# A change to a kernel

A Trainium2 kernel in raw Bass. Each change is traced through the code before it is run; then its result is given, and at the end why.

## The inputs

From the reference program:

~~~python
kernel_name = 'mk_gnn_preln_d4_gnn_r32_34ef06'
~~~

The reference program's inputs, by name, type and shape:

~~~text
x: float32 [3125, 256]
src: int32 [53125]
dst: int32 [53125]
edge_attr_4: float32 [53125, 4]
edge_attr_64: float32 [53125, 64]
L0_gnn_gamma: float32 [256]
L0_gnn_beta: float32 [256]
L0_gnn_W1: float32 [256, 256]
L0_gnn_a_src1: float32 [4, 64]
L0_gnn_a_dst1: float32 [4, 64]
L0_gnn_b1: float32 [256]
L0_gnn_W2: float32 [256, 256]
L0_gnn_a_src2: float32 [8, 32]
L0_gnn_a_dst2: float32 [8, 32]
L0_gnn_b2: float32 [256]
L0_gnn_Wu: float32 [512, 256]
L0_gnn_bu: float32 [256]
L1_gnn_mlp_w: float32 [5, 512, 256]
L1_gnn_mlp_b: float32 [5, 256]
L1_gnn_ew1: float32 [5, 1, 128]
L1_gnn_ew2: float32 [5, 3, 128]
L1_gnn_bn_g: float32 [5, 256]
L1_gnn_bn_b: float32 [5, 256]
L2_gnn_W: float32 [256, 256]
L2_gnn_b: float32 [256]
L3_gnn_W1: float32 [256, 576]
L3_gnn_b1: float32 [256]
L3_gnn_W2: float32 [256, 256]
L3_gnn_b2: float32 [256]
L3_gnn_W_ih: float32 [768, 256]
L3_gnn_b_ih: float32 [768]
L3_gnn_W_hh: float32 [768, 256]
L3_gnn_b_hh: float32 [768]
~~~

## The kernel

This version passes the check below. Parts that the changes do not touch are left out, as marked.

~~~python
from contextlib import ExitStack
import numpy as np
import concourse.bass as bass
from concourse import mybir
F32 = mybir.dt.float32
F16 = mybir.dt.float16
BF16 = mybir.dt.bfloat16
I32 = mybir.dt.int32
U32 = mybir.dt.uint32
ALU = mybir.AluOpType
ACT = mybir.ActivationFunctionType
AX = mybir.AxisListType
ET = mybir.EngineType
P = 128
N = 3125
NT = -(-N // P)
NP = NT * P
D = 256
E = 53125
CH = -(-E // P)
EP = CH * P
U = 4
GR = 128
NB = 4
S = GR * NB
GROUPS = S // U
CHX = CH + U
SL = 440
assert SL >= CH + NT - 1 and S >= CH + NT - 1 + NT * (U - 1) - (U - 1) and GROUPS % 4 == 0
KB = 4
KP = CH // KB
PARTS = ((0, 4), (4, 2), (6, 4), (10, 2))
BODY = 12
PRE = 32
PRE_PLAN, PRE_WEIGHTS = 3, 5
LATE_ROUNDS, LATE_ATT, LATE_UNI, LATE_NORM = 16, 4, 16, 16
LATE = -256.0
# ... lines 38 to 40 left out
HJ = 425
HP = E // HJ
HB = 17
HW = 16
HD = 512
HEAD = HD // HW + 1
SUMS = HW * HEAD
ROW = SUMS + 4
# ... lines 49 to 55 stand in the diff
EJ = EP // P
ENDS = 2
# ... lines 58 to 66 left out
PT = 5
LAG = 3
# ... lines 69 to 74 stand in the diff
class Order:
    def __init__(self, engine, semaphore):
        self.engine, self.semaphore, self.base, self.n = engine, semaphore, 0, 0
    def did(self, instruction):
        instruction.then_inc(self.semaphore, 1)
        self.n += 1
        return self.n
    def need(self, n):
        self.engine.wait_ge(self.semaphore, self.base + n)
    def link(self, instruction):
        self.need(self.did(instruction))
# ... lines 86 to 103 left out
    _, values = nc.values_load_multi_w_load_instructions(
        table[0:1, bass.ds(at, count)], engines=[engine], min_val=0, max_val=top,
        skip_runtime_bounds_check_because="the table is clamped to this range when it is made")
    return values
def program(nc, a, out):
    top = ExitStack()
    with top:
        def sb(name, shape, dt, ctx=top):
            return ctx.enter_context(nc.sbuf_tensor(name, shape, dt))
        def ps(name, shape, dt, ctx):
            return ctx.enter_context(nc.psum_tensor(name, shape, dt))
        def sem(name, over_stages=False):
            handle = nc.alloc_semaphore(name=name)
            (lasting if over_stages else of_stage).append(handle)
            return handle
# ... lines 119 to 129 left out
        iota_row = sb("iota_row", [P, P], F32)
        pidx = sb("pidx", [P, 1], F32)
        ident = sb("ident", [P, P], F32)
        ident16 = sb("ident16", [P, P], F16)
        lower = sb("lower", [P, P], F32)
        ones = sb("ones", [P, P], F32)
        iota_bf = sb("iota_bf", [P, P], BF16)
        ident_bf = sb("ident_bf", [P, P], BF16)
        deg = sb("deg", [P, NT], F32)
# ... lines 139 to 158 left out
        zeros = sb("zeros", [P, ZF], F16, early)
# ... lines 160 to 165 left out
        own_place = sb("own_place", [P, 2], F32, early)
        mask = sb("mask", [P, 2, 2 * P], BF16, early)
        place_pre = sb("place_pre", [P, PRE], I32, early)
        number_pre = sb("number_pre", [P, PRE], F16, early)
        src_raw = sb("src_raw", [KP, KB, P], I32, early)
        dst_raw = sb("dst_raw", [KP, KB, P], I32, early)
# ... lines 172 to 176 left out
        src_all = sb("src_all", [P, EJ], I32, early)
        edges_in = sem("edges_in", True)
        raw_in, placed, pre_ready = sem("raw_in", True), sem("placed", True), sem("pre_ready", True)
# ... lines 180 to 187 left out
        count_dram = dram("count_dram", [KD + TRASH, 1], F16)
        fold_dram = dram("fold_dram", [D, 3 * D], F32)
# ... lines 190 to 224 stand in the diff
                    nc.gpsimd.memset(blank[:, :, 0:ED + 1], 0).then_inc(blank_ready, 1)
                    nc.gpsimd.memset(blank[:, :, ED + 1:], -1).then_inc(blank_ready, 1)
                    nc.gpsimd.iota(iota_i[:], pattern=[[1, P]], base=0, channel_multiplier=0).then_inc(iota_made, 1)
# ... lines 228 to 235 stand in the diff
                    o.did(nc.vector.memset(ones[:], 1.0))
                    o.link(nc.vector.tensor_copy(pidx[:], pidx_i[:]))
                    o.did(nc.vector.tensor_scalar(ident[:], iota_row[:], pidx[:, 0:1], None, ALU.is_equal))
# ... lines 239 to 275 stand in the diff
                    pool.wait_ge(placed, c * 16)
                    pool.nop().then_inc(waits_passed, 1)
                nc.gpsimd.indirect_dma_start(
                    count_dram, bass.IndirectOffsetOnAxis(ap=place_pre[:, c:c + 1].bitcast(U32), axis=0),
                    number_pre[:, c:c + 1], None, compute_op=ALU.add).then_inc(placed, 16)
        def scatter_late(pool, first, last):
            for n in range(first, last):
                pool.wait_ge(late_made, 2 * n + 2)
                pool.wait_ge(placed, (CH - 2 * LATE_ROUNDS + 2 * n) * 16)
# ... lines 285 to 327 left out
                def _(dve):
                    made.extend(norm_vector(dve, name, source))
                @block.scalar
                def _(act):
                    norm_root(act, *made)
        def apply_tiles(source, target, ready):
            for t in range(NT):
                nc.scalar.activation(target[:, t, :], source[:, t, :], ACT.Relu, bias=shift[:, t:t + 1], scale=rstd[:, t:t + 1]).then_inc(ready, 1)
        with_acc = top.enter_context(ExitStack())
        acc = sb("acc", [P, NT, ROW], F32, with_acc)
# ... lines 338 to 344 left out
        with ExitStack() as ctx:
            col = sb("col", [NT, 8], F32, ctx)
            col_i = sb("col_i", [NT, 4], I32, ctx)
            chunks_bc = sb("chunks_bc", [NT, P], F32, ctx)
            first_bc = sb("first_bc", [NT, P], F32, ctx)
            tri_ex = sb("tri_ex", [NT, NT], F32, ctx)
# ... lines 351 to 368 left out
            key_row = sb("key_row", [KP, KB, P], F32, ctx)
            pen_row = sb("pen_row", [GR, NB, P], F32, ctx)
# ... lines 371 to 376 stand in the diff
            per_part = sb("per_part", [P, NT], F32, ctx)
            upper = sb("upper", [P, P], F32, ctx)
# ... lines 379 to 384 left out
            first_all = ps("c_first_all", [P, 512], F32, ctx)
            s_order, iotas_made, count_sums, counts_ready, steps_ready = (sem("c_" + x) for x in (
# ... lines 387 to 390 left out
            few = ps("few", [P, 512], F32, ctx)
            turned = [ps(f"turned{i}", [P, 512], F32, ctx) for i in range(4)]
            plan = sem("plan")
            pe_few, rows_in, table_out, table_in = sem("pe_few"), sem("rows_in"), sem("table_out"), sem("table_in")
            pre_in, key_ready, pen_out, turned_ready, turned_used = (
# ... lines 396 to 401 stand in the diff
                @block.gpsimd
                def _(pool):
# ... lines 404 to 409 stand in the diff
                                           (attrrow[:, b].rearrange("p e c -> p (e c)"), "attr4")):
                            table = a[name].rearrange("(c e) -> c e", c=CHX) if name != "attr4" else \
                                a[name].rearrange("(c e) f -> c (e f)", c=CHX)
# ... lines 413 to 426 stand in the diff
                    nc.tensor.matmul(few[0:GR, 96:96 + NT], first_bc[:, 0:GR], ident[0:NT, 0:NT], start=True, stop=True).then_inc(pe_few, 1)
                    n = 0
# ... lines 429 to 435 left out
                    nc.tensor.matmul(sums[0:NT, 32:33], per_part[:], ones[:, 0:1], start=True, stop=True).then_inc(count_sums, 1)
# ... lines 437 to 442 stand in the diff
                        pe.wait_ge(row_ready, 1 + n)
                        for b in range(NB):
                            t = nc.tensor.transpose(turned[n % 4][:, b * GR:(b + 1) * GR], rows[:, b, :], ident[0:GR, 0:GR])
                        t.then_inc(turned_ready, 1)
                        n += 1
                    for c in range(4):
                        pe.wait_ge(turned_used, n - 3)
                        for b in range(NB):
                            t = nc.tensor.transpose(turned[n % 4][:, b * GR:(b + 1) * GR], attrrow[:, b, :, c], ident[0:GR, 0:GR])
                        t.then_inc(turned_ready, 1)
# ... lines 453 to 458 stand in the diff
                    for n, (one, two) in enumerate((("a_src1", "a_src2"), ("a_dst1", "a_dst2"))):
# ... lines 460 to 474 left out
                @block.vector
# ... lines 476 to 493 stand in the diff
                    o.link(nc.vector.tensor_copy(col[:, 6:8], col_i[:, 2:4]))
                    o.did(TS(first_bc[:], ones[0:NT, :], col[:, 6:7], None, ALU.mult))
                    o.link(TT(col[:, CHUNKS:CHUNKS + 1], col[:, 7:8], col[:, 6:7], ALU.subtract))
# ... lines 497 to 500 left out
                    o.link(nc.vector.tensor_copy(col[:, CHUNKS:CHUNKS + 1], col_i[:, 1:2]))
                    o.link(TS(chunks_bc[:], ones[0:NT, :], col[:, CHUNKS:CHUNKS + 1], float(U), ALU.mult, ALU.mult))
# ... lines 503 to 509 stand in the diff
                    spread = [GR, NB, NT]
                    o.link(TT(sel[:], step_f[:].unsqueeze(2).broadcast_to(spread), incl_row[:].unsqueeze(1).broadcast_to(spread), ALU.is_ge))
# ... lines 512 to 517 left out
                    o.did(TS(tile_c[:], tile_f[:], float(NT - 1), None, ALU.min))
                    o.did(TS(tile_off[:], tile_f[:], float(P), None, ALU.mult))
# ... lines 520 to 532 stand in the diff
                    o.need(o.n)
                    pairs = [P, CH // 2, 2]
# ... lines 535 to 541 stand in the diff
                    dve.wait_ge(edges_in, 16)
                    s.link(TS(src_all[:], src_all[:], 7, None, ALU.logical_shift_right))
# ... lines 544 to 566 left out
                    TT(place_pre[:].rearrange("p (n c) -> p n c", c=2), pre_f[:].rearrange("p (n c) -> p n c", c=2),
                       own_place[:].unsqueeze(1).broadcast_to([P, PRE // 2, 2]), ALU.add).then_inc(pre_ready, 1)
# ... lines 569 to 571 left out
                    s.link(TS(tile_i[:], tile_i[:], 7, None, ALU.logical_shift_right))
                    s.link(nc.vector.tensor_copy(tile_n[:, 1:2], tile_i[:]))
# ... lines 574 to 579 stand in the diff
                    s.did(nc.vector.scalar_tensor_tensor(offset[:, 0:NT], sums[:, 64:64 + NT], float(P), offset[:, 0:NT], ALU.mult, ALU.add))
                    s.link(nc.vector.tensor_copy(tile_n[:, 2:3], sums[0:NT, 96:97]))
# ... lines 582 to 595 left out
                    dve.nop().then_inc(row_ready, 1)
                    targets = (src_step[:], dl_step[:], last_step[:]) + tuple(attr4_step[:, :, c] for c in range(4))
# ... lines 598 to 608 stand in the diff
                    act.dma_start(pre_rep, key_dram[0:PRE * P].rearrange("(t e) -> t e", e=4 * P).partition_broadcast(P)).then_inc(pre_in, 16)
                    norm_root(act, *norms[0])
                    apply_tiles(x_sb, h0, h0_ready)
                    norm_root(act, *norms[1])
        with ExitStack() as ctx:
# ... lines 614 to 627 left out
            with nc.Block() as block:
# ... lines 629 to 660 left out
                def _(pool):
                    scatter_early(pool, PRE_PLAN, PRE_WEIGHTS)
                @block.scalar
                def _(act):
                    act.wait_ge(dvar, 1)
                    nc.scalar.activation(dinv[:], dsmall[:, 1, :], ACT.Sqrt).then_inc(droot, 1)
                @block.tensor
                def _(pe):
                    pe.wait_ge(w_ready, 1)
                    for k in range(2):
                        nc.tensor.matmul(p_b[:, 0:HD], gb[:, k, 1:2], wall[:, k, 0:HD], start=(k == 0), stop=(k == 1))
                    for k in range(2):
                        m = nc.tensor.matmul(p_b[:, 512:512 + 2 * HW], gb[:, k, 1:2], wall[:, k, HD:], start=(k == 0), stop=(k == 1))
                    m.then_inc(bias_mm, 1)
                    pe.wait_ge(bias_sb, 2)
                    nc.tensor.matmul(p_h[0][:], ones[0:1, :], bw[:, 0:HD], start=True, stop=True)
                    nc.tensor.matmul(p_s[0][:], ones[0:1, :], bw[:, HD:], start=True, stop=True).then_inc(bias_rep, 1)
# ... lines 678 to 682 left out
            with nc.Block() as block:
                @block.gpsimd
                def _(pool):
                    scatter_early(pool, PRE_WEIGHTS, PRE // 2)
                @block.scalar
                def _(act):
                    for t in range(NT):
                        if t >= 2:
                            act.wait_ge(zT_ps, t - 1)
                        nc.scalar.activation(zs[:, t % 2, :], h0[:, t, :], ACT.Identity, bias=shift[:, t:t + 1],
                                             scale=rstd[:, t:t + 1]).then_inc(z_ready, 1)
# ... lines 694 to 731 left out
                def _(sp):
                    for t in range(NT):
                        sp.wait_ge(score_out, t + 1)
                        sp.dma_start(att_dram[t * P:(t + 1) * P, :], acc[:, t, :]).then_inc(rows_out, 16)
                    sp.wait_ge(rows_out, 16 * NT)
# ... lines 737 to 759 left out
        with ExitStack() as ctx:
# ... lines 761 to 763 left out
            with ExitStack() as inner:
                idx = [sb(f"idx{r}", [P, U], I32, inner) for r in range(4)]
                rows = [sb(f"rows{r}", [P, U, ROW], F32, inner) for r in range(4)]
# ... lines 767 to 785 left out
                scale = [sb(f"scale{q}", [P, HW], F32, inner) for q in range(2)]
# ... lines 787 to 799 left out
                def heads(ap):
# ... lines 801 to 803 left out
                with nc.Block() as block:
                    @block.sync
                    def _(sp):
                        def work(g, k, i):
# ... lines 808 to 817 left out
                            sp.dma_start(key_rep[q][:, 0:n, :].rearrange("p u e -> p (u e)"),
                                         key_dram[bass.ds(i * (BODY * P) + (PRE + first) * P, n * P)].partition_broadcast(P)).then_inc(rep_in[q], 16)
# ... lines 820 to 824 left out
                    def _(act):
# ... lines 826 to 832 left out
                        def edge_hot(g, r):
# ... lines 834 to 841 left out
                            nc.scalar.activation(hot[r][:], away[:], ACT.Relu, bias=1.0, scale=-1.0).then_inc(hot_ready, 1)
                        def node_hot(g, q, n):
# ... lines 844 to 846 left out
                            nc.scalar.activation(apart[:], dl_rep[q][:], ACT.Abs, bias=pidx[:, 0:1], scale=-1.0).then_inc(apart_ready, 1)
                            act.wait_ge(apart_ready, g + 1)
                            nc.scalar.activation(hotT[:], apart[:], ACT.Relu, bias=1.0, scale=-1.0).then_inc(hotT_ready, 1)
                        def rescale(g, q):
                            act.wait_ge(fall_ready, g + 1)
                            nc.scalar.activation(scale[q][:], fall[q][:], ACT.Exp).then_inc(scale_ready, 1)
# ... lines 853 to 883 left out
                    def _(pool):
                        def gather(r, u):
                            nc.gpsimd.indirect_dma_start(
                                rows[r][:, u, :], None, att_dram,
                                bass.IndirectOffsetOnAxis(ap=idx[r][:, u:u + 1].bitcast(U32), axis=0)).then_inc(rows_in[r], 16)
# ... lines 889 to 927 left out
                    def _(pe):
                        def turn(g):
# ... lines 930 to 933 left out
                            nc.tensor.transpose(p_in[:], scores[:], ident[:]).then_inc(turned_in, 1)
# ... lines 935 to 965 left out
                        def keep_clock(k, n, fresh=False):
                            for i in range(n):
                                nc.tensor.matmul(p_out[k % 2][:, i % 2, 272:], ident_bf[:], mask[:, 1, 0:240], start=fresh, stop=True,
                                                 skip_group_check=True)
# ... lines 970 to 1001 left out
                    def _(dve):
# ... lines 1003 to 1018 left out
                        def run_ends(g):
# ... lines 1020 to 1022 left out
                            TT(rhs[:, :, 0:HW], p_run[:], last_step[:, grp].unsqueeze(2).broadcast_to([P, U, HW]), ALU.mult).then_inc(rhs_ready, 1)
# ... lines 1024 to 1036 left out
                        def falls(g, q, tile):
                            TT(fall[q][:], flat(tab[:, bass.ds(tile, 1), HW:]), best[:], ALU.subtract).then_inc(fall_ready, 1)
# ... lines 1039 to 1041 left out
                        def alike(g, k, i, n, late):
# ... lines 1043 to 1047 left out
                            one = STT(same[:, n, :], key_rep[k % 2][:, n // 2 * 2:n // 2 * 2 + 2, :].rearrange("p u e -> p (u e)"),
                                      column(key_raw, i * BODY + (PRE + first + n)), mask[:, n % 2, :], ALU.is_equal, ALU.mult,
                                      accum_out=number[k][:, n:n + 1])
# ... lines 1051 to 1058 left out
                        def at_place(k, i, late):
# ... lines 1060 to 1062 left out
                            if late and k == 2:
                                TT(place_late[:, bass.ds(i, 1), :], place_f[:, 1:2, :], own_place[:].unsqueeze(1), ALU.add).then_inc(late_made, 1)
# ... lines 1065 to 1178 left out
            with ExitStack() as inner:
# ... lines 1180 to 1199 left out
                with nc.Block() as block:
                    @block.sync
                    def _(sp):
# ... lines 1203 to 1207 left out
                        for piece, row in enumerate((FEAT, FEAT_LO)):
                            sp.dma_start(count_dram[row * NP:(row + 4) * NP, :].rearrange("(q p) o -> q (p o)", p=P), feat[:, piece, :]).then_inc(feat_out, 16)
# ... lines 1210 to 1214 left out
                    def _(pool):
                        scatter_late(pool, LATE_ATT, LATE_UNI)
                    @block.vector
                    def _(dve):
# ... lines 1219 to 1223 left out
                        TT(feat_rest[:], p_feat[:], feat[:, 0, :], ALU.subtract).then_inc(feat_low, 1)
# ... lines 1225 to 1277 left out
                    def _(pe):
                        nc.tensor.transpose(p_feat[:], F_sb[:].rearrange("p c t -> p (c t)"), ident[:]).then_inc(feat_turned, 1)
# ... lines 1280 to 1314 left out
        with ExitStack() as ctx:
# ... lines 1316 to 1346 left out
            with nc.Block() as block:
                @block.scalar
                def _(act):
                    apply_tiles(x_sb, h1, s_applied)
                @block.gpsimd
                def _(pool):
                    scatter_late(pool, LATE_NORM, LATE_ROUNDS)
                    pool.wait_ge(placed, CH * 16)
                @block.sync
                def _(sp):
                    sp.wait_ge(s_in, 16 * 13)
                    sp.wait_ge(feat_out, 32)
                @block.tensor
                def _(pe):
                    for t in range(NT):
                        if t >= 2:
                            pe.wait_ge(s_taken, t - 1)
                        pe.wait_ge(s_applied, t + 1)
                        for m in range(2):
                            k = nc.tensor.transpose(p_turn[t % 2][:, m, :], h1[:, t, m * P:(m + 1) * P], ident[:])
                        k.then_inc(s_turned, 1)
                @block.vector
                def _(dve):
                    nc.vector.memset(bn_rs[:, 1, :], 1.0)
                    nc.vector.memset(bn_rs[:, 2, :], 0.0)
                    for t in range(NT):
                        dve.wait_ge(s_turned, t + 1)
                        nc.vector.tensor_copy(hT[:, :, t * P:(t + 1) * P], p_turn[t % 2][:]).then_inc(s_taken, 1)
# ... lines 1375 to 1431 left out
            with nc.Block() as block:
# ... lines 1433 to 1500 left out
                def _(act):
                    act.nop().then_inc(new_ready, 2)
                    def take_new(l, c):
                        act.wait_ge(news, l * (2 * NC) + c * 2 + 2)
                        for m in range(2):
                            act.wait_ge(new_taken, l * (2 * NC) + c * 2 + m + 3)
                            act.nop().then_inc(waits_passed, 1)
                            nc.scalar.activation(hT[:, m, bass.ds(c * W, W)], node_sum[m][:], ACT.Relu,
                                                 bias=bn_tab[:, bass.ds(l, 1), 0, m]).then_inc(new_ready, 1)
                    def norm_piece(piece):
                        own = slice(piece * PT * P, min((piece + 1) * PT * P, FEAT))
                        for m in range(2):
                            r = nc.scalar.activation(hT[:, m, own], hT[:, m, own], ACT.Relu, bias=bn_rs[:, 2, m:m + 1],
                                                     scale=bn_rs[:, 1, m:m + 1])
                        r.then_inc(scaled, 1)
                    with act.Fori(0, LAYERS) as l:
                        act.wait_ge(scales_ready, l + 1)
                        norm_piece(0)
                        for t in range(NT + 1):
# ... lines 1520 to 1525 left out
                            if t < NT:
                                act.wait_ge(turned, l * NT + t + 1)
                                nc.scalar.activation(parts[:, t, :, 0, :], p_turn[t % 2][:], ACT.Copy, scale=dinv[:, t:t + 1]).then_inc(high_ready, 1)
# ... lines 1529 to 1588 left out
                def _(pe):
                    for t in range(NT):
                        if t >= 2:
                            pe.wait_ge(s_taken, NT + t - 1)
                        for m in range(2):
                            k = nc.tensor.transpose(p_turn[t % 2][:, m, :], hT[:, m, t * P:(t + 1) * P], ident[:])
                        k.then_inc(s_turned, 1)
                @block.vector
                def _(dve):
                    for t in range(NT):
                        dve.wait_ge(s_turned, NT + t + 1)
                        nc.vector.tensor_tensor(x_sb[:, t, :].rearrange("p (m d) -> p m d", m=2), x_sb[:, t, :].rearrange("p (m d) -> p m d", m=2),
                                                p_turn[t % 2][:], ALU.add).then_inc(s_taken, 1)
        end_stage()
        with ExitStack() as ctx:
# ... lines 1604 to 1609 left out
            rows = [sb(f"g_rows{q}", [P, NP], F16, ctx) for q in range(2)]
# ... lines 1611 to 1633 left out
                def _(sp):
                    sp.dma_start(gw[:], a["L2_W"].rearrange("(k p) d -> p k d", k=2)).then_inc(g_in, 16)
                    sp.dma_start(g_brow[:], a["L2_b"].partition_broadcast(P)).then_inc(g_in, 16)
                    for t in range(2):
                        load_rows(sp, t, t)
                    for t in range(4):
                        load_turned(sp, t, t)
# ... lines 1641 to 1661 left out
                def _(act):
                    apply_tiles(x_sb, hx, applied)
                    for t in range(NT + 1):
                        if t < NT:
                            act.wait_ge(hw_ready, t + 1)
                            nc.scalar.copy(hw_parts[:, t, 0, :], hx[:, t, :]).then_inc(high_ready, 1)
                        if t > 0:
                            act.wait_ge(rest_ready, t)
                            nc.scalar.mul(hw_parts[:, t - 1, 1, :], rest[(t - 1) % 2][:], LO).then_inc(low_ready, 1)
# ... lines 1671 to 1696 left out
                def _(sp):
                    def load_over(t, q):
                        sp.wait_ge(counted, t + 1)
                        sp.nop().then_inc(waits_passed, 1)
                        load_rows(sp, t, q % 2)
                        sp.wait_ge(conv_ready, t - 3)
                        sp.nop().then_inc(waits_passed, 1)
                        load_turned(sp, t, q)
                    for t in (2, 3):
                        sp.wait_ge(counted, t + 1)
                        load_rows(sp, t, t % 2)
                    with sp.Fori(1, NT // 4) as i:
                        for q in range(4):
                            load_over(i * 4 + q, q)
                    load_over(NT - 1, 0)
                @block.tensor
                def _(pe):
                    def work(t, q, i):
                        pe.wait_ge(rowsT_in[q], i * 16 + 16)
                        pe.wait_ge(x_added, t + 1)
                        for k in range(NT):
                            m = nc.tensor.matmul(p_conv[q % 2][:].rearrange("p n d -> p (n d)"), rowsT[q][:, k, :],
                                                 hw_parts[:, k].rearrange("p n d -> p (n d)"), start=(k == 0), stop=(k == NT - 1))
                        m.then_inc(conv_ready, 1)
                    source_tiles(pe, work)
                    work(NT - 1, 0, NT // 4)
# ... lines 1723 to 1796 left out
                        def _(pool):
                            nc.gpsimd.memset(agg_sum[:], 0.0).then_inc(w_zero, 1)
# ... lines 1799 to 2087 left out
                def _(sp):
                    sp.dma_start(wh[:], a["m_W_hhT"].rearrange("(k p) d -> p k d", k=2)).then_inc(u_in, 16)
                    for name, row in (("m_b_ih", bi), ("m_b_hh", bh)):
                        sp.dma_start(row[:], a[name].partition_broadcast(P)).then_inc(u_in, 16)
                    sp.wait_ge(fold_out, 32)
                    sp.dma_start(wi[:], fold_dram.rearrange("(k p) d -> p k d", k=2)).then_inc(u_in, 16)
                    sp.dma_start(b2[:], fold_bias_dram.partition_broadcast(P)).then_inc(u_in, 16)
                @block.gpsimd
                def _(pool):
                    def store(t, q, i):
                        pool.wait_ge(rows_ready, t + 1)
                        pool.nop().then_inc(waits_passed, 1)
                        pool.dma_start(out[bass.ds(t * P, P), :], x_sb[:, bass.ds(t, 1), :].rearrange("p o d -> p (o d)")).then_inc(stored, 16)
                    with pool.Fori(0, NT - 1) as t:
                        store(t, 0, 0)
                    pool.wait_ge(rows_ready, NT)
                    pool.dma_start(out[(NT - 1) * P:N, :], x_sb[0:N - (NT - 1) * P, NT - 1, :]).then_inc(stored, 16)
                    pool.wait_ge(stored, 16 * NT)
# ... lines 2106 to 2201 left out
def kernel(**inputs):
# ... lines 2203 to 2205 left out
    def padded(array, rows, fill=0):
        whole = np.full((rows,) + array.shape[1:], fill, array.dtype)
# ... lines 2208 to 2226 left out
~~~

## The check

Each version is built for the chip and then run in the instruction-level simulator with its race detector on. The run must end, and the outputs must be finite and agree with the reference within bounds. A version can fail by a data race, a semaphore race, a deadlock, NaN or inf, wrong values, a read of memory that it has not written, or a refusal by the build. The simulator fills memory that was never written with NaN and refuses most reads of bytes that still belong to an earlier tile.

## Change 1, to the kernel above

~~~diff
--- before.py
+++ after.py
@@ -49,7 +49,7 @@
 HALF = ROW // 2
 KD = NP * NP
 ZF = 4000
-PLAN_CHUNKS = 20
+PLAN_CHUNKS = 41
 ED = 64
 PADSRC, PADDST = NP - 1, 4095
 TRASH = 1024
@@ -69,6 +69,7 @@
 LO = 2048.0
 FEAT, FEAT_LO = NP - 64, NP - 32
 BLANK = 5
+BOUNDS = NT + 1
 assert HP * HJ == E and HJ % HB == 0
 assert EJ * P == EP and EJ % (2 * RJ) == 0 and EP - E <= P and SL % BLANK == 0 and PADSRC * NP + PADDST < KD + TRASH
 assert N <= FEAT and FEAT // P == NT - 1 and NP == NT * P
@@ -190,35 +191,20 @@
         fold_bias_dram = dram("fold_bias_dram", [3 * D], F32)
         fold_out = sem("fold_out", True)
         by_src = count_dram[0:KD, :].rearrange("(p n) o -> p (n o)", p=NP)
+        dst_in, x_in = sem("dst_in"), sem("x_in")
+        zeros_ready, zeros_out = sem("zeros_ready"), sem("zeros_out", True)
+        NZ = KD // (P * ZF)
         with ExitStack() as ctx:
             iota_i = sb("iota_i", [P, P], I32, ctx)
             pidx_i = sb("pidx_i", [P, 1], I32, ctx)
-            dst_i = sb("dst_i", [HP, HJ], I32, ctx)
-            lo_i = sb("lo_i", [HP, HJ], I32, ctx)
-            hi_i = sb("hi_i", [HP, HJ], I32, ctx)
-            lo_f = sb("lo_f", [HP, HJ], BF16, ctx)
-            hi_f = sb("hi_f", [HP, HJ], BF16, ctx)
-            lo_hot = sb("lo_hot", [HP, 2, HB, P], BF16, ctx)
-            hi_hot = sb("hi_hot", [HP, 2, HB, NT], BF16, ctx)
-            hist = ps("hist", [P, NT], F32, ctx)
-            dst_in, x_in, iota_made = sem("dst_in"), sem("x_in"), sem("iota_made")
-            count_order, hots_ready, hots_used = sem("count_order"), sem("hots_ready"), sem("hots_used")
-            zeros_ready, zeros_out, hist_zero = sem("zeros_ready"), sem("zeros_out", True), sem("hist_zero")
-            NZ = KD // (P * ZF)
+            iota_made, iota_order = sem("iota_made"), sem("iota_order")
             with nc.Block() as block:
                 @block.sync
                 def _(sp):
-                    sp.dma_start(dst_i[:], a["dst"][0:E].rearrange("(p j) -> p j", p=HP)).then_inc(dst_in, 16)
+                    for rows, name, there in ((dst_raw, "dst", dst_in), (src_raw, "src", raw_in)):
+                        sp.dma_start(rows[:], a[name][0:EP].rearrange("(b p e) -> p b e", b=KB, p=KP)).then_inc(there, 16)
+                    sp.dma_start(src_all[:], a["src"][0:EP].rearrange("(p j) -> p j", p=P)).then_inc(edges_in, 16)
                     sp.dma_start(x_sb[:], a["x"].rearrange("(t p) d -> p t d", p=P)).then_inc(x_in, 16)
-                    for rows, name in ((src_raw, "src"), (dst_raw, "dst")):
-                        sp.dma_start(rows[:], a[name][0:EP].rearrange("(b p e) -> p b e", b=KB, p=KP)).then_inc(raw_in, 16)
-                    sp.dma_start(src_all[:], a["src"][0:EP].rearrange("(p j) -> p j", p=P)).then_inc(edges_in, 16)
-                    sp.wait_ge(zeros_ready, 1)
-                    whole = count_dram[0:KD, :].rearrange("(z p f) o -> z p (f o)", z=NZ, p=P)
-                    with sp.Fori(0, NZ) as z:
-                        sp.dma_start(whole[bass.ds(z, 1)].rearrange("z p f -> (z p) f"), zeros[:]).then_inc(zeros_out, 16)
-                    sp.dma_start(count_dram[KD:KD + TRASH, :].rearrange("(p f) o -> p (f o)", p=P), zeros[:, 0:TRASH // P]).then_inc(zeros_out, 16)
-                    sp.wait_ge(x_in, 16)
                 @block.gpsimd
                 def _(pool):
                     nc.gpsimd.memset(zeros[:], 0.0).then_inc(zeros_ready, 1)
@@ -228,8 +214,7 @@
                     nc.gpsimd.iota(pidx_i[:], pattern=[[0, 1]], base=0, channel_multiplier=1).then_inc(iota_made, 1)
                 @block.vector
                 def _(dve):
-                    o = Order(dve, count_order)
-                    nc.vector.memset(hist[:], 0.0).then_inc(hist_zero, 1)
+                    o = Order(dve, iota_order)
                     dve.wait_ge(iota_made, 2)
                     o.did(nc.vector.tensor_copy(iota_row[:], iota_i[:]))
                     o.did(nc.vector.tensor_copy(iota_bf[:], iota_i[:]))
@@ -239,37 +224,7 @@
                     o.did(nc.vector.tensor_scalar(ident16[:], iota_row[:], pidx[:, 0:1], None, ALU.is_equal))
                     o.did(nc.vector.tensor_scalar(ident_bf[:], iota_row[:], pidx[:, 0:1], None, ALU.is_equal))
                     o.did(nc.vector.tensor_scalar(lower[:], iota_row[:], pidx[:, 0:1], None, ALU.is_lt))
-                    dve.wait_ge(dst_in, 16)
-                    o.did(nc.vector.tensor_scalar(lo_i[:], dst_i[:], P - 1, None, ALU.bitwise_and))
-                    o.link(nc.vector.tensor_scalar(hi_i[:], dst_i[:], 7, None, ALU.logical_shift_right))
-                    o.did(nc.vector.tensor_copy(lo_f[:], lo_i[:]))
-                    o.link(nc.vector.tensor_copy(hi_f[:], hi_i[:]))
-                    with dve.Fori(0, HJ // HB) as b:
-                        with_slot = bass.ds(b % 2, 1)
-                        dve.wait_ge(hots_used, b + 1)
-                        nc.vector.tensor_tensor(
-                            lo_hot[:, with_slot].rearrange("p o j n -> p (o j) n"),
-                            iota_bf[0:HP].unsqueeze(1).broadcast_to([HP, HB, P]),
-                            lo_f[:, bass.ds(b * HB, HB)].unsqueeze(2).broadcast_to([HP, HB, P]), ALU.is_equal)
-                        nc.vector.tensor_tensor(
-                            hi_hot[:, with_slot].rearrange("p o j n -> p (o j) n"),
-                            iota_bf[0:HP, 0:NT].unsqueeze(1).broadcast_to([HP, HB, NT]),
-                            hi_f[:, bass.ds(b * HB, HB)].unsqueeze(2).broadcast_to([HP, HB, NT]),
-                            ALU.is_equal).then_inc(hots_ready, 1)
-                    dve.wait_ge(hots_used, HJ // HB + 2)
-                    nc.vector.tensor_copy(deg[:], hist[:])
-                @block.tensor
-                def _(pe):
-                    pe.wait_ge(hist_zero, 1)
-                    pe.nop().then_inc(hots_used, 2)
-                    with pe.Fori(0, HJ // HB) as b:
-                        pe.wait_ge(hots_ready, b + 1)
-                        for j in range(HB):
-                            last = nc.tensor.matmul(
-                                hist[:], lo_hot[:, bass.ds(b % 2, 1), j, :].rearrange("p o n -> p (o n)"),
-                                hi_hot[:, bass.ds(b % 2, 1), j, :].rearrange("p o n -> p (o n)"),
-                                start=False, stop=True, skip_group_check=True)
-                        last.then_inc(hots_used, 1)
+                    o.need(o.n)
         def scatter_early(pool, first, last):
             for c in range(2 * first, 2 * last):
                 if c % 2 == 0:
@@ -371,6 +326,22 @@
             last_row = sb("last_row", [GR, NB, P], F32, ctx)
             pre_rep = acc[:, 0:PRE // 4, 0:4 * P]
             edge_i = sb("edge_i", [P, EJ], I32, ctx)
+            head_f = sb("head_f", [KP, KB], F32, ctx)
+            head_cross = acc[0:KP, 2 * PRE // 4 + 5, 0:CH].rearrange("p (b c) -> p b c", b=KB)
+            heads = acc[:, 2 * PRE // 4, 0:CH]
+            bound = sb("bound", [BOUNDS, 4], F32, ctx)
+            bound_i = sb("bound_i", [BOUNDS, 1], I32, ctx)
+            bound_row = sb("bound_row", [BOUNDS, P], I32, ctx)
+            bound_hot = sb("bound_hot", [BOUNDS, CH], BF16, ctx)
+            next_one = sb("next_one", [P, P], F32, ctx)
+            last_one = sb("last_one", [1, P], F32, ctx)
+            node_f = sb("node_f", [P, NT], F32, ctx)
+            node_half = sb("node_half", [P, NT], F32, ctx)
+            node_sign = acc[:, 2 * PRE // 4 + 1:2 * PRE // 4 + 5, 0:CH // 2].bitcast(BF16)
+            node_n = sb("node_n", [P, 3, NT], F32, ctx)
+            node_i = sb("node_i", [P, NT], I32, ctx)
+            node_rows = acc[:, PRE // 4:PRE // 4 + NT // 4 + 1, 0:4 * P].bitcast(I32)
+            node_start = sb("node_start", [P, NT + 1], F32, ctx)
             edge_f = sb("edge_f", [P, EJ], F32, ctx)
             in_tile = sb("in_tile", [P, 4, EJ], BF16, ctx)
             every = sb("every", [P, EJ], BF16, ctx)
@@ -396,6 +367,10 @@
                 sem("pre_in"), sem("key_ready"), sem("pen_out"), sem("turned_ready"), sem("turned_used"))
             steps_made = sem("steps_made")
             row_ready = sem("row_ready")
+            cross_ready, heads_there, heads_ready, signs, signs_ready = (
+                sem("c_" + x) for x in ("cross_ready", "heads_there", "heads_ready", "signs", "signs_ready"))
+            bound_ready, bound_in, tiles_ready, nodes_ready, nodes_in, starts_ready, next_there = (
+                sem("c_" + x) for x in ("bound_ready", "bound_in", "tiles_ready", "nodes_ready", "nodes_in", "starts_ready", "next_there"))
             COUNT, START, END, CHUNKS, FIRST, SOME = range(6)
             norms = []
             with nc.Block() as block:
@@ -404,6 +379,10 @@
                     nc.gpsimd.iota(step_i[:], pattern=[[GR, NB]], base=0, channel_multiplier=1).then_inc(steps_made, 1)
                     nc.gpsimd.iota(edge_i[:], pattern=[[1, EJ]], base=0, channel_multiplier=EJ).then_inc(iotas_made, 1)
                     nc.gpsimd.iota(iota_s[:], pattern=[[1, SL]], base=0, channel_multiplier=0).then_inc(iotas_made, 1)
+                    by_chunk = a["dst"].rearrange("(c e) -> c e", c=CHX)
+                    pool.wait_ge(bound_ready, 1)
+                    nc.gpsimd.indirect_dma_start(
+                        bound_row[:], None, by_chunk, bass.IndirectOffsetOnAxis(ap=bound_i[:, 0:1].bitcast(U32), axis=0)).then_inc(bound_in, 16)
                     pool.wait_ge(row_ready, 1)
                     for b in range(NB):
                         for rows, name in ((srcrow[:, b, :], "src"), (dstrow[:, b, :], "dst"),
@@ -413,14 +392,21 @@
                             nc.gpsimd.indirect_dma_start(
                                 rows, None, table, bass.IndirectOffsetOnAxis(ap=chunk_i[:, b:b + 1].bitcast(U32), axis=0)
                             ).then_inc(rows_in, 16)
+                    pool.wait_ge(nodes_ready, 1)
+                    for t in range(NT):
+                        nc.gpsimd.indirect_dma_start(
+                            node_rows[:, t // 4, t % 4 * P:(t % 4 + 1) * P], None, by_chunk, bass.IndirectOffsetOnAxis(ap=node_i[:, t:t + 1].bitcast(U32), axis=0)
+                        ).then_inc(nodes_in, 16)
                     pool.wait_ge(zeros_out, 16 * (NZ + 1))
                     pool.wait_ge(pre_ready, 1)
                     scatter_early(pool, 0, PRE_PLAN)
                 @block.tensor
                 def _(pe):
-                    nc.tensor.matmul(few[0:NT, 0:1], deg[:], ones[:, 0:1], start=True, stop=True).then_inc(pe_few, 1)
-                    pe.wait_ge(plan, 4)
-                    nc.tensor.matmul(few[0:NT, 1:2], tri_ex[:], col[:, COUNT:COUNT + 1], start=True, stop=True).then_inc(pe_few, 1)
+                    pe.wait_ge(cross_ready, 1)
+                    nc.tensor.matmul(first_all[:, 0:CH], ones[0:KP, :], head_cross.rearrange("p b c -> p (b c)"),
+                                     start=True, stop=True).then_inc(heads_there, 1)
+                    pe.wait_ge(tiles_ready, 1)
+                    nc.tensor.matmul(few[0:NT, 0:1], next_one[0:BOUNDS, 0:NT], bound[:, 2:3], start=True, stop=True).then_inc(pe_few, 1)
                     pe.wait_ge(plan, PLAN_CHUNKS)
                     nc.tensor.matmul(few[0:GR, 32:32 + NT], chunks_bc[:, 0:GR], tri_in[:], start=True, stop=True)
                     nc.tensor.matmul(few[0:GR, 64:64 + NT], chunks_bc[:, 0:GR], tri_ex[:], start=True, stop=True)
@@ -437,6 +423,9 @@
                     pe.wait_ge(steps_ready, 1)
                     nc.tensor.matmul(sums[:, 64:64 + NT], steps_bc[:], tri_ex[:], start=True, stop=True)
                     nc.tensor.matmul(sums[0:NT, 96:97], tri_in[:], tile_n[:, 1:2], start=True, stop=True).then_inc(count_sums, 1)
+                    pe.wait_ge(starts_ready, 1)
+                    nc.tensor.matmul(few[:, 128:128 + NT], next_one[:], node_start[:, 0:NT], start=True, stop=False)
+                    nc.tensor.matmul(few[:, 128:128 + NT], last_one[:], node_start[0:1, 1:], start=False, stop=True).then_inc(next_there, 1)
                     pe.wait_ge(steps_ready, 2)
                     nc.tensor.matmul(first_all[:, 0:SL], ones[0:NT, :], passed[:], start=True, stop=True).then_inc(count_sums, 1)
                     for what, rows in (("src", src_f), ("dl", dl_row), ("last", last_row)):
@@ -453,6 +442,11 @@
                         n += 1
                 @block.sync
                 def _(sp):
+                    sp.wait_ge(zeros_ready, 1)
+                    whole = count_dram[0:KD, :].rearrange("(z p f) o -> z p (f o)", z=NZ, p=P)
+                    with sp.Fori(0, NZ) as z:
+                        sp.dma_start(whole[bass.ds(z, 1)].rearrange("z p f -> (z p) f"), zeros[:]).then_inc(zeros_out, 16)
+                    sp.dma_start(count_dram[KD:KD + TRASH, :].rearrange("(p f) o -> p (f o)", p=P), zeros[:, 0:TRASH // P]).then_inc(zeros_out, 16)
                     for k in range(2):
                         sp.dma_start(wall[:, k, 0:256], a["W1"][k * P:(k + 1) * P, :]).then_inc(w_in, 16)
                         sp.dma_start(wall[:, k, 256:512], a["W2"][k * P:(k + 1) * P, :]).then_inc(w_in, 16)
@@ -476,18 +470,48 @@
                 def _(dve):
                     o = Order(dve, plan)
                     TT, TS = nc.vector.tensor_tensor, nc.vector.tensor_scalar
-                    dve.wait_ge(raw_in, 32)
+                    dve.wait_ge(dst_in, 16)
+                    o.link(nc.vector.tensor_copy(head_f[:], dst_raw[:, :, 0]))
+                    cross = [KP, KB, KP]
+                    o.link(TT(head_cross, ident[0:KP, 0:KP].unsqueeze(1).broadcast_to(cross), head_f[:].unsqueeze(2).broadcast_to(cross), ALU.mult))
+                    dve.nop().then_inc(cross_ready, 1)
+                    o.did(TS(bound[:, 0:1], pidx[0:BOUNDS], float(P), None, ALU.mult))
+                    o.did(TS(node_f[:], iota_row[:, 0:NT], float(P), pidx[:, 0:1], ALU.mult, ALU.add))
+                    o.did(nc.vector.memset(every[:], 1.0))
+                    o.did(TS(next_one[:], iota_row[:], 1.0, pidx[:, 0:1], ALU.add, ALU.is_equal))
+                    o.link(TS(node_half[:], node_f[:], -0.5, None, ALU.add))
+                    dve.wait_ge(heads_there, 1)
+                    o.link(nc.vector.tensor_copy(heads, first_all[:, 0:CH]))
+                    dve.nop().then_inc(heads_ready, 1)
+                    o.link(nc.vector.scalar_tensor_tensor(bound_hot[:], heads[0:BOUNDS, :], bound[:, 0:1], every[0:BOUNDS, :],
+                                                          ALU.is_lt, ALU.mult, accum_out=bound[:, 1:2]))
+                    o.link(TS(bound[:, 2:3], bound[:, 1:2], -1.0, 0.0, ALU.add, ALU.max))
+                    o.link(nc.vector.tensor_copy(bound_i[:], bound[:, 2:3]))
+                    dve.nop().then_inc(bound_ready, 1)
+                    dve.wait_ge(raw_in, 16)
                     o.link(nc.vector.scalar_tensor_tensor(key_row[:], src_raw[:], float(NP), dst_raw[:], ALU.mult, ALU.add))
                     dve.nop().then_inc(key_ready, 1)
                     o.did(TS(tri_ex[:], iota_row[0:NT, 0:NT], pidx[0:NT, 0:1], None, ALU.is_gt))
                     o.did(TS(tri_in[:], iota_row[0:NT, 0:NT], pidx[0:NT, 0:1], None, ALU.is_ge))
+                    o.did(TS(last_one[:], iota_row[0:1, :], float(P - 1), None, ALU.is_equal))
+                    o.did(nc.vector.memset(node_start[:, NT:], float(E)))
+                    o.did(TS(own_place[:, 0:1], pidx[:], float(KD), None, ALU.add))
+                    o.did(TS(own_place[:, 1:2], pidx[:], float(KD + P), None, ALU.add))
+                    o.did(nc.vector.memset(mask[:, 0, P:], 1.0))
+                    o.did(nc.vector.memset(mask[:, 1, 0:P], LATE))
+                    o.did(TS(mask[:, 0, 0:P], lower[:], LATE - 1.0, 1.0, ALU.mult, ALU.add))
+                    o.did(TS(mask[:, 1, P:], lower[:], LATE - 1.0, 1.0, ALU.mult, ALU.add))
+                    dve.wait_ge(bound_in, 16)
+                    o.link(nc.vector.scalar_tensor_tensor(bound_hot[:, 0:P], bound_row[:], bound[:, 0:1], every[0:BOUNDS, 0:P],
+                                                          ALU.is_lt, ALU.mult, accum_out=bound[:, 3:4]))
+                    o.link(nc.vector.scalar_tensor_tensor(bound[:, 2:3], bound[:, 2:3], float(P), bound[:, 3:4], ALU.mult, ALU.add))
+                    dve.nop().then_inc(tiles_ready, 1)
+                    o.did(nc.vector.tensor_copy(col_i[:, 0:1], bound[0:NT, 2:3]))
+                    o.link(nc.vector.tensor_copy(col[:, START:START + 1], bound[0:NT, 2:3]))
                     dve.wait_ge(pe_few, 1)
-                    o.link(nc.vector.tensor_copy(col[:, COUNT:COUNT + 1], few[0:NT, 0:1]))
-                    dve.wait_ge(pe_few, 2)
-                    o.did(nc.vector.tensor_copy(col_i[:, 0:1], few[0:NT, 1:2]))
-                    o.link(nc.vector.tensor_copy(col[:, START:START + 1], few[0:NT, 1:2]))
+                    o.link(nc.vector.tensor_copy(col[:, END:END + 1], few[0:NT, 0:1]))
+                    o.link(TT(col[:, COUNT:COUNT + 1], col[:, END:END + 1], col[:, START:START + 1], ALU.subtract))
                     o.did(TS(col[:, SOME:SOME + 1], col[:, COUNT:COUNT + 1], 0.5, None, ALU.is_ge))
-                    o.link(TT(col[:, END:END + 1], col[:, START:START + 1], col[:, COUNT:COUNT + 1], ALU.add))
                     o.link(TS(col[:, END:END + 1], col[:, END:END + 1], -1.0, 0.0, ALU.add, ALU.max))
                     o.link(nc.vector.tensor_copy(col_i[:, 1:2], col[:, END:END + 1]))
                     o.link(TS(col_i[:, 2:4], col_i[:, 0:2], 7, None, ALU.logical_shift_right))
@@ -503,7 +527,7 @@
                     assert o.n == PLAN_CHUNKS
                     dve.wait_ge(steps_made, 1)
                     o.did(nc.vector.tensor_copy(step_f[:], step_i[:]))
-                    dve.wait_ge(pe_few, 3)
+                    dve.wait_ge(pe_few, 2)
                     o.did(nc.vector.tensor_copy(incl_row[:], few[0:GR, 32:32 + NT]))
                     o.link(nc.vector.tensor_copy(base_row[:], few[0:GR, 96:96 + NT]))
                     o.link(TT(base_row[:], base_row[:], few[0:GR, 64:64 + NT], ALU.subtract))
@@ -520,13 +544,13 @@
                     o.link(nc.vector.tensor_copy(chunk_i[:], chunk_f[:]))
                     o.link(nc.vector.tensor_copy(table_i[:], tile_c[:]))
                     dve.nop().then_inc(row_ready, 1)
+                    dve.wait_ge(signs_ready, 1)
+                    o.link(TS(node_n[:, 1, :], node_n[:, 0, :], 0.5, CH / 2 - 1.0, ALU.mult, ALU.add))
+                    o.link(TS(node_n[:, 1, :], node_n[:, 1, :], 0.0, None, ALU.max))
+                    o.link(nc.vector.tensor_copy(node_i[:], node_n[:, 1, :]))
+                    dve.nop().then_inc(nodes_ready, 1)
+                    dve.wait_ge(x_in, 16)
                     norms.append(norm_vector(dve, "n0", x_sb))
-                    o.did(TS(own_place[:, 0:1], pidx[:], float(KD), None, ALU.add))
-                    o.did(TS(own_place[:, 1:2], pidx[:], float(KD + P), None, ALU.add))
-                    o.did(nc.vector.memset(mask[:, 0, P:], 1.0))
-                    o.did(nc.vector.memset(mask[:, 1, 0:P], LATE))
-                    o.did(TS(mask[:, 0, 0:P], lower[:], LATE - 1.0, 1.0, ALU.mult, ALU.add))
-                    o.did(TS(mask[:, 1, P:], lower[:], LATE - 1.0, 1.0, ALU.mult, ALU.add))
                     dve.wait_ge(turned_ready, 1)
                     nc.vector.tensor_copy(key_raw[:], turned[0][:, 0:CH]).then_inc(turned_used, 1)
                     dve.wait_ge(turned_used, 1)
@@ -535,7 +559,6 @@
                     o.did(TT(key_off[:], key_raw[:].rearrange("p (n c) -> p n c", c=2), own_place[:].unsqueeze(1).broadcast_to(pairs), ALU.subtract))
                     s = Order(dve, s_order)
                     s.did(TS(upper[:], iota_row[:], pidx[:, 0:1], None, ALU.is_gt))
-                    s.did(nc.vector.memset(every[:], 1.0))
                     s.did(nc.vector.memset(offset[:], 0.0))
                     dve.wait_ge(iotas_made, 2)
                     s.did(nc.vector.tensor_copy(edge_f[:], edge_i[:]))
@@ -574,6 +597,15 @@
                     s.link(TS(steps_bc[:], ones[0:NT, :], tile_n[:, 1:2], None, ALU.mult))
                     s.link(nc.vector.tensor_copy(offset[:, 0:NT], sums[:, 0:NT]))
                     dve.nop().then_inc(steps_ready, 1)
+                    dve.wait_ge(nodes_in, 16 * NT)
+                    for t in range(NT):
+                        if t >= 4:
+                            s.need(n - 3)
+                        n = s.did(nc.vector.scalar_tensor_tensor(in_tile[:, t % 4, 0:P], node_rows[:, t // 4, t % 4 * P:(t % 4 + 1) * P], node_f[:, t:t + 1], every[:, 0:P],
+                                                                 ALU.is_lt, ALU.mult, accum_out=node_n[:, 2, t:t + 1]))
+                    s.need(n)
+                    s.link(nc.vector.scalar_tensor_tensor(node_start[:, 0:NT], node_n[:, 1, :], float(P), node_n[:, 2, :], ALU.mult, ALU.add))
+                    dve.nop().then_inc(starts_ready, 1)
                     dve.wait_ge(h0_ready, NT)
                     norms.append(norm_vector(dve, "n1", h0))
                     dve.wait_ge(count_sums, 2)
@@ -598,11 +630,22 @@
                     for n, target in enumerate(targets, 1):
                         dve.wait_ge(turned_ready, n + 1)
                         nc.vector.tensor_copy(target, turned[n % 4][:, 0:S]).then_inc(turned_used, 1)
+                    dve.wait_ge(next_there, 1)
+                    TT(deg[:], few[:, 128:128 + NT], node_start[:, 0:NT], ALU.subtract)
                     dve.wait_ge(count_sums, 3)
                     TS(by_src_first[:], first_all[:, 0:SL], float(P), None, ALU.mult)
                     TS(by_src_table[:], first_all[0:1, 0:SL], float(NT - 1), None, ALU.min)
                 @block.scalar
                 def _(act):
+                    c = Order(act, signs)
+                    act.wait_ge(heads_ready, 1)
+                    for t in range(NT):
+                        if t >= 4:
+                            c.need(n - 3)
+                        n = c.did(nc.scalar.activation(node_sign[:, t % 4, :], heads, ACT.Sign, bias=node_half[:, t:t + 1], scale=-1.0,
+                                                       accum_out=node_n[:, 0, t:t + 1]))
+                    c.need(n)
+                    act.nop().then_inc(signs_ready, 1)
                     act.wait_ge(key_ready, 1)
                     act.dma_start(key_dram.rearrange("(b p e) -> p b e", b=KB, p=KP), key_row[:]).then_inc(key_out, 16)
                     act.wait_ge(key_out, 16)
~~~

### Trace

1. Hunks in order.
   - Constants: `PLAN_CHUNKS` goes from 20 to 41, and `BOUNDS` = 26 is new.
   - First block: the histogram and its buffers, PSUM bank and semaphores go. The row loads are reordered, with `dst_raw` on `dst_in` and `src_raw` on `raw_in`. The zero stores and the `x_in` wait leave, and `o.need(o.n)` ends the block.
   - Plan buffers: `bound*`, `node_*`, `next_one` and `last_one` are new, along with views into `acc` rows 8 to 14 and 16 to 21.
   - Semaphores: twelve new ones.
   - Pool: one gather of bounds and 25 gathers of node rows.
   - PE: a broadcast of chunk heads, a shifted bound, and two matmuls into `few[:, 128:153]`.
   - SP: the zero stores arrive here.
   - Vector: head, bound and node arithmetic; the mask and own_place writes move up; `deg` is computed at the end.
   - Scalar: 25 Sign activations over `heads`.

2. Does the constant 41 hold? In the old code the printed Order steps before the hidden lines 497 to 500 number 14, with two after them. 20 then implies four hidden steps. In the new code the steps are: head_f 1, head_cross 2, bound 3, node_f 4, every 5, next_one 6, node_half 7, heads 8, bound_hot 9, bound 10, bound_i 11, key_row 12, tri 13 and 14, last_one 15, node_start 16, own_place 17 and 18, mask 19 to 22, bound_hot 23, bound 24, START pair 25 and 26, END 27, COUNT 28, SOME 29, END 30, col_i 31 and 32, col 33, first_bc 34, CHUNKS 35. Adding four and two gives 41, so the assert and the PE wait agree.

3. Do the `acc` views overlap? `pre_rep` takes rows 0 to 7. `node_rows` takes 8 to 14, since 25 // 4 + 1 = 7. `heads` is row 16, `node_sign` rows 17 to 20, `head_cross` row 21. ROW is 532, so 512 and 416 words fit. The views are disjoint.

4. Head broadcast. `dst_raw[p, b, 0]` is the head of chunk b*104+p. `ident * head_f` summed through `ones[0:KP, :]` puts it at column b*104+p of `first_all[:, 0:416]`, inside one bank. PE waits `cross_ready`, whose nop follows a link. Vector reads after `heads_there`.

5. Bounds, assuming dst is sorted. For tile 0 the count of heads below 0 is 0, max(-1, 0) = 0, and the row count is 0, so the start is 0. For row 25 (3200) all 416 heads are below; chunk 415 holds 5 real edges when the tail is filled high, giving 415*128+5 = 53125 = E. The shift matrix has `next_one[p, j]` = 1 where j+1 = p, so END of tile j is bound j+1. COUNT and END are right.

6. The Vector run feeding this, instruction by instruction, by waits:
   - Step 2 is `o.link(TT(head_cross...))`, followed by a nop.
   - Step 3 is `o.did(TS(bound[:, 0:1]...))`.
   - Step 4 is `o.did(TS(node_f[:], iota_row[:, 0:NT], float(P), pidx[:, 0:1], ...))`.
   - Step 5 is `o.did(memset(every))`.
   - Step 6 is `o.did(TS(next_one[:]...))`.
   - Step 7 is `o.link(TS(node_half[:], node_f[:], -0.5, None, ALU.add))`.

   Does anything order step 7's read of `node_f` after step 4's write? `did` only increments, and `link` waits after its own instruction. The last wait before step 7 is for plan >= 2, so plan >= 4 is never awaited before the read. The write and the read are on one engine with no semaphore between them.

7. Is queue order enough? The Trainium skill's VectorE page says the drain does not make a same-engine read-after-write safe, and that a semaphore is expected. It also records that one intervening op removed the stale read on silicon, and here two intervene. That is a measurement, though, not an ordering that a race detector would see. The kernel itself waits at greater distance: `c.need(n - 3)` and `s.need(n - 3)` guard slot reuse four instructions apart. The pair `node_f` to `node_half` is therefore unordered on every schedule.

8. Sign counts. Sign(node - 0.5 - head) sums to 2k-416. `0.5 * sum + 207` is k-1, clamped at 0, an exact integer. Scalar waits `heads_ready`, after link 8, so `node_half` has landed. `signs_ready` follows `c.need(n)`. Slots t % 4 are guarded: at t=4, n-3 is t=0's count, and at t=24 it is t=20's.

9. Node gathers. Pool waits `nodes_ready`, and Vector waits `nodes_in` at 400 = 16*25. The first four writes to `in_tile` follow the link on `offset`. `node_start` is linked before `starts_ready`. The PE result is start(node+1): partition j < 127 takes partition j+1 of the same tile, and partition 127 takes `node_start[0, t+1]`, with E at the end. The pair uses start=True then False back to back in one bank, with no other open group printed there. Hidden PE lines 429 to 435 may also use `few`; that is not settled.

10. Moved waits. `key_row` needs both raw loads: `dst_in` 16 and `raw_in` 16 are both awaited. `norm_vector` on `x_sb` now follows `dve.wait_ge(x_in, 16)`. The zero stores wait `zeros_ready`, and the scatter waits 16*21 on `zeros_out`, matching 20 stores plus one. `lower` and `iota_row` are covered by `o.need(o.n)` at the end of the first block. `every` is written at 5 and read at 9, after links 7 and 8. `own_place` and `mask` lie before several links.

11. Cycles? Pool's order is bound, rows, nodes, zeros. Vector reaches `bound_ready`, then `row_ready`, then waits `signs_ready`, which needs only `heads_ready`. PE's order is heads, tiles, plan, and each is reached by Vector without waiting on a later PE step. No cycle shows.

12. Weighing. Arithmetic, counts, bank use and cross-engine waits hold in the printed lines. The one fault found is the unwaited read of `node_f` by the `node_half` instruction, met early in the plan block whatever the timing. Values would probably be right in practice, so a race report is the forecast first failure.

Verdict before the run: it fails with a data race (chance of passing: 14 in 100).

### Result

The version failed with a data race.

~~~text
RaceCondition: Single-core race (core 0)
READ(node_f) without proper synchronization with prior op WRITE(node_f) which is DVE instruction #12, but this READ is only synchronized with DVE instructions through #10.
Prior Instruction I-345 : DVE TensorScalarPtr out=[dt.float32@node_f_set:[[25, 128], [1, 25]]] in=[dt.float32@iota_row_set:[[128, 128], [1, 25]], 128, dt.float32@pidx_set:[[1, 128], [1, 1]]] op0=AluOpType.mult reverse0=False op1=AluOpType.add reverse1=False apply_transpose=False is_tensor_scalar_addr=False is_scalar_tensor_tensor=False is_tensor_tensor_scan=False negate_second_output=False  update:S[plan]++1
Current Instruction I-348 : DVE TensorScalarPtr out=[dt.float32@node_half_set:[[25, 128], [1, 25]]] in=[dt.float32@node_f_set:[[25, 128], [1, 25]], -0.5] op0=AluOpType.add reverse0=False op1=AluOpType.bypass reverse1=False apply_transpose=False is_tensor_scalar_addr=False is_scalar_tensor_tensor=False is_tensor_tensor_scan=False negate_second_output=False  update:S[plan]++1
~~~

## Trying a fix

Steps 6 and 7 of the trace found this fault. The message's prior WRITE, DVE #12, is plan step 4 into `node_f`; the current READ is step 7, which makes `node_half` and is ordered only through #10, plan step 2. A wait that covers plan 4, or an explicit drain, must come between them; linking `node_f` itself supplies the wait.

~~~diff
--- before.py
+++ after.py
@@ -477,5 +477,5 @@
                     dve.nop().then_inc(cross_ready, 1)
                     o.did(TS(bound[:, 0:1], pidx[0:BOUNDS], float(P), None, ALU.mult))
-                    o.did(TS(node_f[:], iota_row[:, 0:NT], float(P), pidx[:, 0:1], ALU.mult, ALU.add))
+                    o.link(TS(node_f[:], iota_row[:, 0:NT], float(P), pidx[:, 0:1], ALU.mult, ALU.add))
                     o.did(nc.vector.memset(every[:], 1.0))
                     o.did(TS(next_one[:], iota_row[:], 1.0, pidx[:, 0:1], ALU.add, ALU.is_equal))
~~~

`link` increments `plan` once, as `did` does, so `PLAN_CHUNKS` stays 41; its wait for 4 puts the write of `node_f` before the read. The awaited increment is Vector's own, so no cycle arises. The other printed pairs, `bound`, `heads`, `every`, `node_n` and `node_start`, each have a wait between write and read. The remaining risk is a second fault in left-out lines, such as their use of `few`, `every` or `in_tile`, or a wrong value. Chance of passing: 82 in 100.

The patched version passed the check.

The run confirms that a `link` on the `node_f` line is enough for the check; the patched version was not run on a chip. The patch cures the fault with a real wait on `plan` at 4. The wait also puts the writes of `every` and `next_one` after that of `node_f`, which neither of them reads. All of the change stays, the count of 41 still holds, and no other printed place needs the mend.

## Why change 1 failed

The rule comes from the message: on Vector, a same-engine read needs a wait or an explicit drain, ahead of the reading instruction, that covers the write. The skill's VectorE page agrees that the DRAIN does not make such a read safe. Nothing protected this pair before the change, because the change adds both lines.

On a chip, the same page reports that one intervening DVE op removed the stale read in its measured cases. Two stand here in the failing version, `every` and `next_one`, so wrong data is unlikely. That is a measurement and no guarantee, and it was not run for this kernel.

The trace in hindsight. The forecast was right. Step 6 decided it, by setting the last wait beside the count of the write. Step 7 rightly kept the page's measurement apart from an ordering. The recount of 41 in step 2, the row views in step 3, `k-1` from the Sign sum in step 8 and the 400 of `nodes_in` in step 9 hold. Step 2 inferred four hidden Order steps from the old 20. Step 9 left open whether hidden PE lines also use `few`, and step 5 assumed sorted `dst` with a high-filled tail. The patched version differs from the failing one in one line, so for the check those doubts and the cycle search of step 11 close without a fault.

To carry over. When a chain of `did` calls is added ahead of a `link`, check for each operand read in it that an earlier wait reaches the count of its write; the `link` on the reading instruction itself waits only afterwards.
